# A change to a kernel

A Trainium2 kernel in raw Bass. Each change is traced through the code before it is run; then its result is given, and at the end why.

## The inputs

From the reference program:

~~~python
kernel_name = 'mk_conv_attn_hybrid_d2_conv_nchw512_r4_4c7895'
~~~

The reference program's inputs, by name, type and shape:

~~~text
x: float32 [4, 128, 16, 16]
L0_conv_wq: float32 [16, 128]
L0_conv_bq: float32 [16]
L0_conv_wk: float32 [16, 128]
L0_conv_bk: float32 [16]
L0_conv_wv: float32 [128, 128]
L0_conv_bv: float32 [128]
L0_conv_gamma: float32 [1]
L1_attn_Wk: float32 [128, 128]
L1_attn_Wq: float32 [128, 128]
L1_attn_Wv: float32 [128, 128]
L1_ffn_gate_w: float32 [8, 128]
L1_ffn_w1: float32 [8, 512, 128]
L1_ffn_b1: float32 [8, 512]
L1_ffn_w2: float32 [8, 128, 512]
L1_ffn_b2: float32 [8, 128]
~~~

## The kernel

This version passes the check below. Parts that the changes do not touch are left out, as marked.

~~~python
import numpy as np
import concourse.bass as bass
from concourse import mybir
from concourse.alu_op_type import AluOpType as ALU
from contextlib import ExitStack
B, C, H, W = 4, 128, 16, 16
TOK = H * W
T = B * TOK
HALF = T // 2
NHALF = T // HALF
C8 = C // 8
QK = 32 + C8
HEADS, DK = 8, 16
E, HID = 8, 512
MT = HID // 128
W2N = 2
J = W // W2N
KQ, K4 = 4, 4
TILES = HALF // 128
EPS = 1e-5
GR, HR = 4, 4
BIG = 1e38
RSQRT_MAGIC = float(0x5F3759DF - (1 << 22))
ID0, AVG0, ONE0, MASK0, INDEX0, CONSTS = 0, 128, 256, 320, 323, 331
def hybrid_program(nc, x_in, x_kh_in_dram, convw, convb, bv, gamma, attw, gate, w12, b1, b2, consts, out):
    f32, f32r, i32 = mybir.dt.float32, mybir.dt.float32r, mybir.dt.int32
    ACT = mybir.ActivationFunctionType
    AX = mybir.AxisListType
    scratch = nc.dram_tensor("attn_scratch", (KQ, 128, K4 * J * W), f32, kind="Internal").ap()
    with ExitStack() as ctx:
        def sb(name, shape, dt=f32):
            return ctx.enter_context(nc.sbuf_tensor(name, shape, dt))
        def sem(name):
            return ctx.enter_context(nc.semaphore(name))
        cst = sb("cst", [128, CONSTS])
        ident, avg = cst[:, ID0:ID0 + 128], cst[:, AVG0:AVG0 + 128]
        ones_par = cst[:, ONE0:ONE0 + 64].rearrange("p (g c) -> p g c", g=2)
        lo_mask, hi_mask, row16 = (cst[:, c:c + 1] for c in (MASK0, MASK0 + 1, MASK0 + 2))
        index = cst[:, INDEX0:INDEX0 + E]
        convw_sb = sb("convw_sb", [128, QK + C])
        convb_sb = sb("convb_sb", [QK, 2])
        bv_sb = sb("bv_sb", [128, C])
        gamma_sb = sb("gamma_sb", [128, 1])
        attw_sb = sb("attw_sb", [128, 5 * 128])
        gate_sb = sb("gate_sb", [128, E])
        b2_sb = sb("b2_sb", [E, 128])
        raw = [sb(f"raw{s}", [128, 2 * HID]) for s in range(2)]
        b1c = [sb(f"b1c{s}", [128, MT]) for s in range(2)]
        wst = [[sb(f"wst{s}_{n}", [128, HID], f32r) for n in ("w1h", "w1l", "w2h", "w2l")] for s in range(2)]
        x_sb = sb("x_sb", [128, T])
        t1 = sb("t1", [128, T])
        t2 = sb("t2", [128, T])
        xn = sb("xn", [128, T])
        dev = sb("dev", [128, T])
        sq = sb("sq", [128, T])
        table = sb("table", [1, 2])
        combB = sb("combB", [128, NHALF, E, HALF])
        room = combB[:, :, :, :].rearrange("p a e t -> p (a e t)")
        A = room[:, 0:2048].rearrange("p (k j v) -> p k j v", k=W, j=J)
        S = room[:, 2048:4096].rearrange("p (q j k v) -> p q j k v", q=KQ, j=J, k=K4)
        AT = room[:, 4096:6144].rearrange("p (t n) -> p t n", t=2)
# ... lines 62 to 83 left out
        comb = sb("comb", [128, NHALF, TILES, E])
        combT = sb("combT", [E, T])
        x2h = sb("x2h", [128, T], f32r)
        x2l = sb("x2l", [128, T], f32r)
        G = sb("G", [128, GR, HALF])
        hh = [sb(f"hh{i}", [128, HALF], f32r) for i in range(HR)]
        hl = [sb(f"hl{i}", [128, HALF], f32r) for i in range(HR)]
        part = sb("part", [128, 2, HALF])
        PS = ctx.enter_context(nc.psum_tensor("PS", [128, 8, 512], f32))
# ... lines 93 to 98 left out
        vT_done, vT_ready, energy_done = sem("vT_done"), sem("vT_ready"), sem("energy_done")
        cmax_ready, shifted, exp_ready = sem("cmax_ready"), sem("shifted"), sem("exp_ready")
        csum_ready, crcp_ready, A_ready = sem("csum_ready"), sem("crcp_ready"), sem("A_ready")
        A_out = [sem(f"A_out{i}") for i in range(KQ)]
        AT_in = [sem(f"AT_in{i}") for i in range(KQ)]
        conv_done, t1_ready = sem("conv_done"), sem("t1_ready")
        table_loaded = sem("table_loaded")
        mean_done, dev_ready, sq_ready = sem("mean_done"), sem("dev_ready"), sem("sq_ready")
        var_done, spread_done, rstd_ready, xn_ready = sem("var_done"), sem("spread_done"), sem("rstd_ready"), sem("xn_ready")
        qkv_done, hi_ready, lo_ready = sem("qkv_done"), sem("hi_ready"), sem("lo_ready")
        v_done, v_ready, vzero = sem("v_done"), sem("v_ready"), sem("vzero")
        raw_done, max_ready, q1_ready = sem("raw_done"), sem("max_ready"), sem("q1_ready")
        nmT_done, nmT_ready = sem("nmT_done"), sem("nmT_ready")
        score_done, prob_ready, pv_done = sem("score_done"), sem("prob_ready"), sem("pv_done")
        rcp_ready, att_ready, t2_ready = sem("rcp_ready"), sem("att_ready"), sem("t2_ready")
        logits_done, x2h_ready, x2l_ready = sem("logits_done"), sem("x2h_ready"), sem("x2l_ready")
        gstep, gap_ready, gexp_ready, comb_ready = sem("gstep"), sem("gap_ready"), sem("gexp_ready"), sem("comb_ready")
        onehot_ready, gsum_ready, grcp_ready = sem("onehot_ready"), sem("gsum_ready"), sem("grcp_ready")
        combT_done, combT_ready, bias_done, acc_ready = sem("combT_done"), sem("combT_ready"), sem("bias_done"), sem("acc_ready")
        combB_done, combB_ready = sem("combB_done"), sem("combB_ready")
        wlo1_ready, wlo2_ready, up_done, gelu_done = sem("wlo1_ready"), sem("wlo2_ready"), sem("up_done"), sem("gelu_done")
        hh_ready, hl_ready, down_done = sem("hh_ready"), sem("hl_ready"), sem("down_done")
        part_ready, acc_done, out_sent = sem("part_ready"), sem("acc_done"), sem("out_sent")
        block = ctx.enter_context(nc.Block())
        def cols(p):
            return slice(p * HALF, (p + 1) * HALF)
        RAW_SLOTS = [[(4, 5), (6, 7)], [(5,), (6,), (7,)]]
        SCORE_SLOTS = [[(0, 1), (2, 3)], [(4,), (5,), (6,)]]
        PV_BANK = [6, 7, 7, 7]
        SLOTS = [4 // len(RAW_SLOTS[p][0]) for p in range(NHALF)]
        def slots_before(p, n):
            return 4 * sum(SLOTS[:p]) + n * SLOTS[p]
        VISITS = NHALF * E
        LAG = 3
        FREE = 12
        WEIGH_LAG = 8
        MEAN_BANK = [0, 4, 4, 4]
        VAR_BANK = [1, 5, 5, 5]
        QK_BANK = [0, 1, 2, 3]
        V_BANK = [4, 6]
        U_BANK, Y_BANK, GATE_BANK = (0, 1), (2, 3), 4
        GATING = [0, 32]
        RAW0, RAW_STEPS, SCORES, UNIT_STEPS, ATTEND_LAST, NORM = 1, 12, 14, 3, 24, 27
        G_LOGITS, G_ORDER, G_EXP, G_WEIGHTS, G_ROWS, G_BIAS, G_SPREAD = 0, 1, 3, 3, 5, 6, 7
        LAST_UNIT = 7
        def raw_slots(n):
            n -= RAW0
            if n < 0 or n >= RAW_STEPS:
                return []
            slots = TILES * SLOTS[1]
            return [(TILES + r // SLOTS[1], r % SLOTS[1])
                    for r in range(n * slots // RAW_STEPS, (n + 1) * slots // RAW_STEPS)]
        def scores_unit(n):
            u, rest = divmod(n - SCORES, UNIT_STEPS)
            return 4 + u if rest == 0 and 0 <= u < 4 else None
        def attend_unit(n):
            return LAST_UNIT if n == ATTEND_LAST else scores_unit(n - UNIT_STEPS) if n < ATTEND_LAST else None
        def spread_experts(g):
            return range(E)[2 * (g - G_SPREAD):2 * (g - G_SPREAD + 1)] if g >= G_SPREAD else []
        @block.sync
        def _(sp):
            for p in range(NHALF):
                sp.dma_start(x_sb[:, cols(p)], x_in[:, cols(p)]).then_inc(x_in_s[p], 16)
            sp.dma_start(x_kh[:, :], x_kh_in_dram).then_inc(x_kh_in, 16)
            sp.dma_start(attw_sb[:, :], attw).then_inc(attw_in, 16)
            def visit_weights(k, s):
                e = k % E if isinstance(k, int) else k - E
                if not (isinstance(k, int) and k < 2):
                    sp.wait_ge(wlo2_ready, k - 1)
                sp.dma_start(raw[s][:, :], w12[bass.ds(e, 1), :, :].rearrange("a p n -> (a p) n")).then_inc(w_in[s], 16)
                if not (isinstance(k, int) and k < 2):
                    sp.wait_ge(gelu_done, MT * (k - 1))
                sp.dma_start(b1c[s][:, :], b1[bass.ds(e, 1), :, :].rearrange("a p n -> (a p) n")).then_inc(b1_in[s], 16)
            for k in range(2):
                visit_weights(k, k)
            for q in range(KQ):
                sp.wait_ge(A_ready, q + 1)
                sp.dma_start(scratch[q], A[:, q * K4:(q + 1) * K4, :, :].rearrange("p k j v -> p (k j v)"))\
                    .then_inc(A_out[q], 16)
            for q in range(KQ):
                sp.wait_ge(A_out[q], 16)
                src = scratch[q].rearrange("(bw h) (k r) -> (h k) bw r", h=H, k=K4)
                dst = AT[64 * (q % 2):64 * (q % 2) + 64, q // 2, :].rearrange("p (bw r) -> p bw r", bw=2 * B)
                sp.dma_start(dst, src).then_inc(AT_in[q], 16)
            for k in range(2, FREE):
                visit_weights(k, k % 2)
            with sp.Fori(FREE // 2, VISITS // 2) as i:
                for s in range(2):
                    visit_weights(2 * i + s, s)
            for p in range(NHALF):
                sp.wait_ge(acc_done, E * (p + 1))
                sp.dma_start(out[:, cols(p)], t2[:, cols(p)]).then_inc(out_sent, 16)
            sp.wait_ge(out_sent, 16 * NHALF)
        @block.gpsimd
        def _(pool):
            nc.gpsimd.memset(vpad[:, :, :, :], 0.0).then_inc(vzero, 1)
            nc.gpsimd.memset(nmx[:, :, :, :], 0.0).then_inc(vzero, 1)
            for q in range(KQ):
                pool.wait_ge(crcp_ready, q + 1)
                a = A[:, q * K4:(q + 1) * K4, :, :].rearrange("p k j v -> p (k j) v")
                nc.gpsimd.tensor_tensor(a, a, crcp[:, q, :].unsqueeze(2).broadcast_to([128, K4 * J, W]), ALU.mult)\
                    .then_inc(A_ready, 1)
            def low_weights(k, s, n):
                pool.wait_ge((whi1_ready, whi2_ready)[n], k + 1)
                nc.gpsimd.tensor_tensor(wst[s][2 * n + 1][:, :], raw[s][:, n * HID:(n + 1) * HID],
                                        wst[s][2 * n][:, :].bitcast(f32), ALU.subtract)\
                    .then_inc((wlo1_ready, wlo2_ready)[n], 1)
            def accumulate(k, s, p):
                pool.wait_ge(part_ready, k + 1)
                if isinstance(k, int) and k % E == 0:
                    pool.wait_ge(acc_ready, p + 1)
                if not (isinstance(k, int) and k == 0):
                    pool.wait_ge(acc_done, k)
                nc.gpsimd.tensor_tensor(t2[:, cols(p)], t2[:, cols(p)], part[:, s, :], ALU.add).then_inc(acc_done, 1)
            for k in range(2):
                low_weights(k, k, 0)
                low_weights(k, k, 1)
            for k in range(1, FREE):
                if k > 1:
                    low_weights(k, k % 2, 0)
                    low_weights(k, k % 2, 1)
                if k >= 3:
                    accumulate(k - 3, (k - 3) % 2, (k - 3) // E)
            for k in range(FREE, E + 4):
                low_weights(k, k % 2, 0)
                low_weights(k, k % 2, 1)
                accumulate(k - 3, (k - 3) % 2, (k - 3) // E)
            with pool.Fori((E + 4) // 2, VISITS // 2) as i:
                for s in range(2):
                    low_weights(2 * i + s, s, 0)
                    low_weights(2 * i + s, s, 1)
                    accumulate(2 * i + s - 3, 1 - s, 1)
            for k in range(VISITS - 3, VISITS):
                accumulate(k, k % 2, 1)
        @block.scalar
        def _(act):
            act.dma_start(convw_sb[:, :], convw).then_inc(convw_in, 16)
            act.dma_start(convb_sb[:, :], convb).then_inc(convw_in, 16)
            act.dma_start(bv_sb[:, :], bv.partition_broadcast(128)).then_inc(bv_in, 16)
            act.dma_start(gamma_sb[:, :], gamma.partition_broadcast(128)).then_inc(bv_in, 16)
            act.dma_start(cst[:, :], consts).then_inc(cst_in, 16)
            act.dma_start(gate_sb[:, :], gate).then_inc(cst_in, 16)
            act.dma_start(b2_sb[:, :], b2).then_inc(cst_in, 16)
            act.wait_ge(convw_in, 32)
            for p in range(NHALF):
                act.wait_ge(proj_done, p + 1)
                for b in range(2):
                    nc.scalar.activation(
                        cq[:, (2 * p + b) * TOK:(2 * p + b + 1) * TOK].rearrange("c (j w h) -> c h w j", j=J, w=W2N),
                        PS[0:C8, p, b * TOK:(b + 1) * TOK].rearrange("c (h w j) -> c h w j", h=H, w=W2N),
                        ACT.Identity, bias=convb_sb[0:C8, 0:1]).then_inc(cq_ready, 1)
            for q in range(KQ):
                act.wait_ge(shifted, q + 1)
                nc.scalar.activation(A[:, q * K4:(q + 1) * K4, :, :].rearrange("p k j v -> p j k v"), S[:, q],
                                     ACT.Exp).then_inc(exp_ready, 1)
            act.wait_ge(cst_in, 48)
            def load_table(function):
                nc.scalar.activation(table[0:1, 0:1], cst[0:1, 0:1], function).then_inc(table_loaded, 1)
            def norm_square(n):
                act.wait_ge(dev_ready, n + 1)
                nc.scalar.activation(sq[:, cols(n % 2)], dev[:, cols(n % 2)], ACT.Square).then_inc(sq_ready, 1)
            def high_weights(k, s, n):
                if n == 0:
                    act.wait_ge(w_in[s], 8 * (k - s) + 16)
                if not (isinstance(k, int) and k < 2):
                    act.wait_ge((up_done, down_done)[n], MT * (k - 1))
                nc.scalar.activation(wst[s][2 * n][:, :], raw[s][:, n * HID:(n + 1) * HID], ACT.Copy)\
                    .then_inc((whi1_ready, whi2_ready)[n], 1)
            def high_part(p, n):
                g = n % 2
                act.wait_ge(qkv_done, 4 * p + n + 1)
                if n < 2:
                    nc.scalar.activation(kh[g][:, cols(p)], PS[:, QK_BANK[n], :], ACT.Copy).then_inc(hi_ready, 1)
                else:
                    if p:
                        act.wait_ge(lo_ready, n + 1)
                    nc.scalar.activation(qh[g][:, :], PS[:, QK_BANK[n], :], ACT.Copy).then_inc(hi_ready, 1)
                    nc.scalar.activation(q1[g][:, cols(p)], PS[:, QK_BANK[n], :], ACT.Identity, scale=hi_mask,
                                         bias=row16).then_inc(q1_ready, 1)
            def exps(u, s):
                p = u // 4
                banks = SCORE_SLOTS[p][(SLOTS[p] * (u % 4) + s) % len(SCORE_SLOTS[p])]
                w = len(banks)
                act.wait_ge(score_done, slots_before(p, u % 4) + s + 1)
                if u >= 2:
                    act.wait_ge(pv_done, u - 1)
                nc.scalar.activation(probs[:, u % 2, w * s:w * s + w, :, :].rearrange("p a b c -> p (a b c)"),
                                     PS[:, banks[0]:banks[0] + w, :].rearrange("p a b -> p (a b)"), ACT.Exp,
                                     scale=DK ** -0.5).then_inc(prob_ready, 1)
            def gate_exp(p):
                act.wait_ge(gap_ready, p + 1)
                nc.scalar.activation(g_exp[:, :], g_gap[:, :], ACT.Exp).then_inc(gexp_ready, 1)
            def comb_copy(p, e):
                act.wait_ge(combB_done, p * E + e + 1)
                nc.scalar.activation(combB[:, p, e, :], PS[:, GATE_BANK, :], ACT.Copy).then_inc(combB_ready, 1)
            def gelu(n, k, s):
                if s % MT == 0:
                    act.wait_ge(b1_in[s // MT], 8 * (k - s // MT) + 16)
                act.wait_ge(up_done, n + 1)
                if not (isinstance(n, int) and n < GR):
                    act.wait_ge(hl_ready, n - GR + 1)
                bias = b1c[s // MT][:, s % MT:s % MT + 1]
                nc.scalar.activation(G[:, s % GR, :], PS[:, U_BANK[s % 2], :], ACT.Gelu, bias=bias)\
                    .then_inc(gelu_done, 1)
            for k in range(2):
# ... lines 304 to 319 left out
            for n in range(MT * FREE):
# ... lines 321 to 325 left out
                if n == NORM:
                    norm_square(3)
                if k and n % MT == 0:
                    high_weights(k + 1, (k + 1) % 2, 0)
                if k and n % MT == MT - 1:
                    high_weights(k + 1, (k + 1) % 2, 1)
                for p in range(NHALF):
                    g = n - GATING[p]
                    if g == G_EXP:
                        gate_exp(p)
                    for e in spread_experts(g):
                        comb_copy(p, e)
            def gelus(i, last):
                for s in range(2 * MT):
                    k = 2 * i + s // MT
                    gelu(2 * MT * i + s, k, s)
                    if not (last and s >= MT):
                        if s % MT == 0:
                            high_weights(k + 1, 1 - s // MT, 0)
                        if s % MT == MT - 1:
                            high_weights(k + 1, 1 - s // MT, 1)
            with act.Fori(FREE // 2, VISITS // 2 - 1) as i:
                gelus(i, False)
            gelus(VISITS // 2 - 1, True)
        @block.vector
        def _(dve):
            dve.wait_ge(convw_in, 32)
            for p in range(NHALF):
                dve.wait_ge(proj_done, p + 1)
                nc.vector.tensor_scalar(ck[:, cols(p)], PS[32:QK, p, :], convb_sb[32:QK, 1:2], None, ALU.add)\
                    .then_inc(ck_ready, 1)
            dve.wait_ge(bv_in, 32)
            for i in range(2):
                dve.wait_ge(vT_done, i + 1)
                nc.vector.tensor_tensor(vT[:, 4 * i:4 * i + 4, :],
                                        PS[:, 4 + i, :].rearrange("p (a c) -> p a c", c=C),
                                        bv_sb[:, :].unsqueeze(1).broadcast_to([128, 4, C]), ALU.add).then_inc(vT_ready, 1)
            def shift(q):
                e = PS[:, q, :].rearrange("p (j k v) -> p j k v", j=J, k=K4)
                dve.wait_ge(energy_done, q + 1)
                nc.vector.tensor_reduce(cmax[:, q], e, AX.X, ALU.max).then_inc(cmax_ready, 1)
                dve.wait_ge(cmax_ready, q + 1)
                nc.vector.tensor_tensor(S[:, q], e, cmax[:, q].unsqueeze(3).broadcast_to([128, J, K4, W]),
                                        ALU.subtract).then_inc(shifted, 1)
            def sums(q):
                dve.wait_ge(exp_ready, q + 1)
                nc.vector.tensor_reduce(csum[:, q], A[:, q * K4:(q + 1) * K4, :, :].rearrange("p k j v -> p (k j) v"),
                                        AX.X, ALU.add).then_inc(csum_ready, 1)
                dve.wait_ge(csum_ready, q + 1)
                nc.vector.reciprocal(crcp[:, q], csum[:, q]).then_inc(crcp_ready, 1)
# ... lines 376 to 381 left out
            def conv_add(p):
                dve.wait_ge(conv_done, 2 * (p + 1))
                if p == 0:
                    for q in range(NHALF):
                        dve.wait_ge(x_in_s[q], 16)
                nc.vector.scalar_tensor_tensor(
                    t1[:, cols(p)].rearrange("p (b n) -> p b n", b=2), PS[:, 4 + 2 * p:6 + 2 * p, 0:TOK],
                    gamma_sb[:, 0:1], x_sb[:, cols(p)].rearrange("p (b n) -> p b n", b=2),
                    ALU.mult, ALU.add).then_inc(t1_ready, 1)
            steps = [0]
            def then(ins):
                steps[0] += 1
                ins.then_inc(gstep, 1)
                dve.wait_ge(gstep, steps[0])
            def norm_dev(n):
                src = (t1, t2)[n // 2]
                dve.wait_ge(mean_done, n + 1)
                nc.vector.tensor_tensor(dev[:, cols(n % 2)], src[:, cols(n % 2)], PS[:, MEAN_BANK[n], :],
                                        ALU.subtract).then_inc(dev_ready, 1)
            def norm_rstd(n):
                dve.wait_ge(var_done, n + 1)
                then(nc.vector.tensor_scalar(nv[:, :], PS[:, VAR_BANK[n], 0:TILES], 0.5, 0.5 * EPS, ALU.mult, ALU.add))
                then(nc.vector.tensor_scalar(ny[:, :].bitcast(i32), nv[:, :].bitcast(i32), -0.5, RSQRT_MAGIC,
                                             ALU.mult, ALU.add))
                for k in range(3):
                    then(nc.vector.tensor_tensor(na[:, :], ny[:, :], ny[:, :], ALU.mult))
                    then(nc.vector.scalar_tensor_tensor(na[:, :], na[:, :], -1.0, nv[:, :], ALU.mult, ALU.mult))
                    last = nc.vector.scalar_tensor_tensor(ny[:, :], na[:, :], 1.5, ny[:, :], ALU.add, ALU.mult)
                    if k < 2:
                        then(last)
                last.then_inc(rstd_ready, 1)
            def norm_out(n):
                dve.wait_ge(spread_done, n + 1)
                nc.vector.tensor_tensor(xn[:, cols(n % 2)], dev[:, cols(n % 2)], PS[:, VAR_BANK[n], :],
                                        ALU.mult).then_inc(xn_ready, 1)
            def low_part(p, n):
                g = n % 2
                dve.wait_ge(hi_ready, 4 * p + n + 1)
                if n < 2:
                    nc.vector.tensor_tensor(kl[g][:, cols(p)], PS[:, QK_BANK[n], :], kh[g][:, cols(p)].bitcast(f32),
                                            ALU.subtract).then_inc(lo_ready, 1)
                else:
                    dve.wait_ge(q1_ready, 2 * p + g + 1)
                    nc.vector.scalar_tensor_tensor(qs[g][:, cols(p)], qh[g][:, :].bitcast(f32), lo_mask,
                                                   PS[:, QK_BANK[n], :], ALU.mult, ALU.add).then_inc(lo_ready, 1)
            def values(p):
                dve.wait_ge(v_done, p + 1)
                dst = vpad[:, TILES * p:TILES * (p + 1), :, :].rearrange("p t h c -> p (t h c)")\
                    .rearrange("p (th r) -> p th r", r=64)
                src = PS[:, V_BANK[p], :].rearrange("p (th r) -> p th r", r=32)
                for par in range(2):
                    nc.vector.tensor_copy(dst[:, :, 48 * par:48 * par + DK], src[:, :, DK * par:DK * (par + 1)])\
                        .then_inc(v_ready, 1)
            def raw_max(t, s):
                p = t // TILES
                n = slots_before(p, t % TILES) + s
                banks = RAW_SLOTS[p][(n - slots_before(p, 0)) % len(RAW_SLOTS[p])]
                w = len(banks)
                dve.wait_ge(raw_done, n + 1)
                cols16 = nmx[:, :, t, :].rearrange("p g (j c) -> p j g c", c=32)[:, w * s:w * s + w, :, DK]
                nc.vector.tensor_reduce(cols16, PS[:, banks[0]:banks[0] + w, :].rearrange("p b (g m) -> p b g m", g=2),
                                        AX.X, ALU.max, negate=True).then_inc(max_ready, 1)
            def max_rows(p):
                for g in range(2):
                    dve.wait_ge(nmT_done, 2 * p + g + 1)
                    nc.vector.tensor_tensor(kl[g][:, cols(p)], kl[g][:, cols(p)].bitcast(f32), PS[:, 4 + g, :],
                                            ALU.add).then_inc(nmT_ready, 1)
            def attend(b):
                tok = slice(b * TOK, (b + 1) * TOK)
                dve.wait_ge(pv_done, 2 * (b + 1))
                nc.vector.reciprocal(att[:, b % 2, :], PS[:, PV_BANK[b], TOK:2 * TOK]).then_inc(rcp_ready, 1)
                dve.wait_ge(rcp_ready, b + 1)
                nc.vector.tensor_tensor(att[:, b % 2, :], PS[:, PV_BANK[b], 0:TOK], att[:, b % 2, :], ALU.mult)                    .then_inc(att_ready, 1)
                dve.wait_ge(att_ready, b + 1)
                nc.vector.tensor_tensor(t2[:, tok], t1[:, tok], att[:, b % 2, :], ALU.add).then_inc(t2_ready, 1)
            def split_x2(p):
                dve.wait_ge(xn_ready, NHALF + p + 1)
                nc.vector.tensor_copy(x2h[:, cols(p)], xn[:, cols(p)]).then_inc(x2h_ready, 1)
                dve.wait_ge(x2h_ready, p + 1)
                nc.vector.tensor_tensor(x2l[:, cols(p)], xn[:, cols(p)], x2h[:, cols(p)].bitcast(f32), ALU.subtract)\
                    .then_inc(x2l_ready, 1)
            def spread(v):
                return v.unsqueeze(2).broadcast_to([128, TILES, E])
            def top_logits(p):
                dve.wait_ge(logits_done, p + 1)
                for t in range(TILES):
                    last = nc.vector.max(g_top[:, t, :], PS[:, GATE_BANK, t * E:(t + 1) * E])
                then(last)
            def top_experts(p):
                for t in range(TILES):
                    last = nc.vector.max_index(g_at[:, t, :], g_top[:, t, :], PS[:, GATE_BANK, t * E:(t + 1) * E])
                then(last)
                nc.vector.tensor_tensor(g_gap[:, :], g_top[:, :, 1], g_top[:, :, 0], ALU.subtract)\
                    .then_inc(gap_ready, 1)
                for k, onehot in enumerate((g_oh1, g_oh2)):
                    nc.vector.tensor_tensor(onehot[:, :, :], index.unsqueeze(1).broadcast_to([128, TILES, E]),
                                            spread(g_at[:, :, k]), ALU.is_equal).then_inc(onehot_ready, 1)
            def top_weights(p):
                dve.wait_ge(gexp_ready, p + 1)
                dve.wait_ge(onehot_ready, 2 * (p + 1))
                nc.vector.tensor_scalar(g_sum[:, :], g_exp[:, :], 1.0, None, ALU.add).then_inc(gsum_ready, 1)
                then(nc.vector.tensor_tensor(g_oh2[:, :, :], g_oh2[:, :, :], spread(g_exp[:, :]), ALU.mult))
                dve.wait_ge(gsum_ready, p + 1)
                nc.vector.reciprocal(g_rcp[:, :], g_sum[:, :]).then_inc(grcp_ready, 1)
                then(nc.vector.tensor_tensor(g_oh1[:, :, :], g_oh1[:, :, :], g_oh2[:, :, :], ALU.add))
                dve.wait_ge(grcp_ready, p + 1)
                nc.vector.tensor_tensor(comb[:, p], g_oh1[:, :, :], spread(g_rcp[:, :]), ALU.mult)\
                    .then_inc(comb_ready, 1)
            def comb_rows(p):
                dve.wait_ge(combT_done, p + 1)
                nc.vector.tensor_copy(combT[:, cols(p)], PS[0:E, GATE_BANK, :]).then_inc(combT_ready, 1)
            def bias_sum(p):
                dve.wait_ge(bias_done, p + 1)
                nc.vector.tensor_tensor(t2[:, cols(p)], t2[:, cols(p)], PS[:, GATE_BANK, :], ALU.add).then_inc(acc_ready, 1)
            def parts(n, s):
                dve.wait_ge(gelu_done, n + 1)
                if not (isinstance(n, int) and n < HR):
                    dve.wait_ge(down_done, n - HR + 1)
                nc.vector.tensor_copy(hh[s % HR][:, :], G[:, s % GR, :]).then_inc(hh_ready, 1)
                dve.wait_ge(hh_ready, n + 1)
                nc.vector.tensor_tensor(hl[s % HR][:, :], G[:, s % GR, :], hh[s % HR][:, :].bitcast(f32), ALU.subtract)\
                    .then_inc(hl_ready, 1)
            def weigh(k, s):
                dve.wait_ge(down_done, MT * (k + 1))
                if isinstance(k, int):
                    if k < 2:
                        dve.wait_ge(combB_ready, k + 1)
                    else:
                        dve.wait_ge(acc_done, k - 1)
                        dve.wait_ge(combB_ready, k + 1)
                    weights = combB[:, k // E, k % E, :]
                else:
                    dve.wait_ge(acc_done, k - 1)
                    weights = combB[:, 1, bass.ds(k - E, 1), :].rearrange("p a t -> p (a t)")
                nc.vector.tensor_tensor(part[:, s, :], PS[:, Y_BANK[s], :], weights, ALU.mult).then_inc(part_ready, 1)
            conv_add(0)
            norm_dev(0)
            conv_add(1)
            norm_rstd(0)
            norm_out(0)
            for n in range(4):
                low_part(0, n)
            dve.wait_ge(vzero, 2)
            values(0)
# ... lines 526 to 542 left out
            for n in range(MT * FREE):
# ... lines 544 to 554 left out
                parts(n, n % (2 * MT))
                if n >= WEIGH_LAG and n % MT == 0:
                    k = (n - WEIGH_LAG) // MT
                    weigh(k, k % 2)
                for p in range(NHALF):
                    g = n - GATING[p]
                    if g == G_LOGITS:
                        top_logits(p)
                    if g == G_ORDER:
                        top_experts(p)
                    if g == G_WEIGHTS:
                        top_weights(p)
                    if g == G_ROWS:
                        comb_rows(p)
                    if g == G_BIAS:
                        bias_sum(p)
                if n == RAW0 + RAW_STEPS:
                    max_rows(1)
            with dve.Fori(FREE // 2, VISITS // 2) as i:
                for s in range(2 * MT):
                    parts(2 * MT * i + s, s)
                    if s % MT == 0:
                        weigh(2 * i + s // MT - WEIGH_LAG // MT, s // MT)
            for k in range(VISITS - WEIGH_LAG // MT, VISITS):
                weigh(k, k % 2)
        @block.tensor
        def _(pe):
            mm = nc.tensor.matmul
            pe.wait_ge(convw_in, 32)
            for p in range(NHALF):
                pe.wait_ge(x_in_s[p], 16)
                mm(PS[0:QK, p, :], convw_sb[:, 0:QK], x_sb[:, cols(p)], start=True, stop=True).then_inc(proj_done, 1)
            pe.wait_ge(x_kh_in, 16)
            for b in range(B):
# ... lines 589 to 595 left out
            pe.wait_ge(cq_ready, B)
            pe.wait_ge(ck_ready, NHALF)
            for q in range(KQ):
                for j in range(J):
# ... lines 600 to 605 left out
            def conv_apply(b, kt):
                last = mm(PS[:, 4 + b, 0:TOK], vT[:, 2 * b + kt, :], AT[:, kt, b * TOK:(b + 1) * TOK],
                          start=(kt == 0), stop=(kt == 1))
                if kt:
                    last.then_inc(conv_done, 1)
            def norm_mean(n):
                p = n % 2
                pe.wait_ge((t1_ready, t2_ready)[n // 2], 2 * (p + 1) if n // 2 else p + 1)
                if n == 1:
                    pe.wait_ge(nmT_ready, 2)
                mm(PS[:, MEAN_BANK[n], :], avg, (t1, t2)[n // 2][:, cols(p)], start=True, stop=True)\
                    .then_inc(mean_done, 1)
            def norm_var(n):
                pe.wait_ge(sq_ready, n + 1)
                for t in range(TILES):
                    last = mm(PS[:, VAR_BANK[n], t:t + 1],
                              sq[:, n % 2 * HALF + t * 128:n % 2 * HALF + (t + 1) * 128], avg[:, 0:1],
                              start=True, stop=True)
                last.then_inc(var_done, 1)
            def norm_spread(n):
                pe.wait_ge(rstd_ready, n + 1)
                for t in range(TILES):
                    last = nc.tensor.transpose(PS[:, VAR_BANK[n], t * 128:(t + 1) * 128],
                                               ny[:, t:t + 1].broadcast_to([128, 128]), ident)
                last.then_inc(spread_done, 1)
            def project(p, n):
                if n == 0:
                    pe.wait_ge(xn_ready, p + 1)
                mm(PS[:, QK_BANK[n], :], attw_sb[:, n * 128:(n + 1) * 128], xn[:, cols(p)], start=True, stop=True)\
                    .then_inc(qkv_done, 1)
            def project_v(p):
                for t in range(TILES):
                    last = mm(PS[:, V_BANK[p], t * 128:(t + 1) * 128],
                              xn[:, p * HALF + t * 128:p * HALF + (t + 1) * 128],
                              attw_sb[:, 512:640], start=True, stop=True)
                last.then_inc(v_done, 1)
            def head_rows(j):
                return slice(32 * j, 32 * j + 32)
            def raw_scores(t, s):
# ... lines 645 to 656 left out
                for a, bank in enumerate(banks):
                    j = len(banks) * s + a
                    for g in range(2):
                        last = mm(PS[:, bank, g * TOK:(g + 1) * TOK], kh[g][head_rows(j), t * 128:(t + 1) * 128],
                                  qs[g][head_rows(j), b * TOK:(b + 1) * TOK], start=True, stop=True)
                last.then_inc(raw_done, 1)
            def max_transpose(p):
                pe.wait_ge(max_ready, slots_before(p, 4))
                if p:
                    pe.wait_ge(combB_ready, E)
                for g in range(2):
                    for t in range(TILES):
                        last = nc.tensor.transpose(PS[:, 4 + g, t * 128:(t + 1) * 128], nmx[:, g, TILES * p + t, :],
                                                   ident)
                    last.then_inc(nmT_done, 1)
            def scores(u, s):
                b, g, p = u // 2, u % 2, u // 4
                pe.wait_ge(nmT_ready, 4 if p else g + 1)
                n = slots_before(p, u % 4) + s
                if n - len(SCORE_SLOTS[p]) >= slots_before(p, 0):
# ... lines 677 to 688 left out
            def attend(u, sums):
                b, g, p = u // 2, u % 2, u // 4
                if not sums:
                    pe.wait_ge(prob_ready, slots_before(p, u % 4 + 1))
                    if g == 0 and b >= 1 and PV_BANK[b] == PV_BANK[b - 1]:
                        pe.wait_ge(t2_ready, b)
                for mt in range(2):
                    for j in range(4):
                        wt = ones_par[:, g, :] if sums else vpad[:, 2 * b + mt, 2 * j + g, :]
                        last = mm(PS[head_rows(j), PV_BANK[b], sums * TOK:(sums + 1) * TOK], wt,
                                  probs[:, u % 2, j, mt, :], start=(not sums and g == 0 and mt == 0),
                                  stop=(g == 1 and mt == 1), skip_group_check=True)
                if sums:
                    last.then_inc(pv_done, 1)
            def logits(p):
                pe.wait_ge(xn_ready, NHALF + p + 1)
                for t in range(TILES):
                    last = mm(PS[:, GATE_BANK, t * E:(t + 1) * E], xn[:, p * HALF + t * 128:p * HALF + (t + 1) * 128],
                              gate_sb[:, :], start=True, stop=True)
                last.then_inc(logits_done, 1)
            def comb_rows(p):
                pe.wait_ge(comb_ready, p + 1)
                for t in range(TILES):
                    last = nc.tensor.transpose(PS[0:E, GATE_BANK, t * 128:(t + 1) * 128], comb[:, p, t, :], ident)
                last.then_inc(combT_done, 1)
            def bias_product(p):
                pe.wait_ge(combT_ready, p + 1)
                mm(PS[:, GATE_BANK, :], b2_sb[:, :], combT[:, cols(p)], start=True, stop=True).then_inc(bias_done, 1)
            def comb_spread(p, e):
                pe.wait_ge(*((combB_ready, p * E + e) if e else (acc_ready, p + 1)))
                for t in range(TILES):
                    last = nc.tensor.transpose(PS[:, GATE_BANK, t * 128:(t + 1) * 128],
                                               comb[:, p, t, e:e + 1].broadcast_to([128, 128]), ident)
                last.then_inc(combB_done, 1)
            def up(n, k, s):
                w, m = wst[s // MT], s % MT
                p = k // E if isinstance(k, int) else 1
                if m == 0:
                    pe.wait_ge(wlo1_ready, k + 1)
                if not (isinstance(n, int) and n < 2):
                    pe.wait_ge(gelu_done, n - 1)
                if isinstance(n, int) and n % (MT * E) == 0:
                    pe.wait_ge(x2l_ready, p + 1)
                if isinstance(n, int) and n == 0:
                    pe.wait_ge(lo_ready, 8)
                o, ms = PS[:, U_BANK[s % 2], :], slice(m * 128, (m + 1) * 128)
                mm(o, w[0][:, ms], x2h[:, cols(p)], start=True, stop=False)
                mm(o, w[0][:, ms], x2l[:, cols(p)], start=False, stop=False)
                mm(o, w[1][:, ms], x2h[:, cols(p)], start=False, stop=True).then_inc(up_done, 1)
            def down(n, k, s):
                w, m = wst[s // MT], s % MT
                if m == 0:
                    pe.wait_ge(wlo2_ready, k + 1)
                    if not (isinstance(k, int) and k < 2):
                        pe.wait_ge(part_ready, k - 1)
                pe.wait_ge(hl_ready, n + 1)
                o, ms = PS[:, Y_BANK[s // MT], :], slice(m * 128, (m + 1) * 128)
                mm(o, w[2][:, ms], hh[s % HR][:, :], start=(m == 0), stop=False)
                mm(o, w[3][:, ms], hh[s % HR][:, :], start=False, stop=False)
                mm(o, w[2][:, ms], hl[s % HR][:, :], start=False, stop=(m == MT - 1)).then_inc(down_done, 1)
            pe.wait_ge(cst_in, 48)
            for kt in range(2):
# ... lines 751 to 791 left out
            for n in range(MT * FREE):
# ... lines 793 to 797 left out
                up(n, n // MT, n % (2 * MT))
                if scores_unit(n):
                    scores(scores_unit(n), 3)
                for p in range(NHALF):
                    g = n - GATING[p]
                    if g == G_LOGITS:
                        logits(p)
                    if g == G_ROWS:
                        comb_rows(p)
                    if g == G_BIAS:
                        bias_product(p)
                    for e in spread_experts(g)[:1]:
                        comb_spread(p, e)
                if n == RAW0 + RAW_STEPS:
                    max_transpose(1)
                if n == NORM:
                    norm_mean(3)
                if n >= LAG:
                    down(n - LAG, (n - LAG) // MT, (n - LAG) % (2 * MT))
                for p in range(NHALF):
                    for e in spread_experts(n - GATING[p])[1:]:
                        comb_spread(p, e)
                if attend_unit(n):
                    attend(attend_unit(n), 0)
                    attend(attend_unit(n), 1)
                if n == NORM + 1:
                    norm_var(3)
                if n == NORM + 2:
                    norm_spread(3)
            with pe.Fori(FREE // 2, VISITS // 2) as i:
                for s in range(2 * MT):
# ... lines 829 to 833 left out
def kernel(**inputs):
# ... lines 835 to 837 left out
    def by_parity(w):
        w = w.reshape(C, HEADS // 2, 2, 1, DK).transpose(0, 2, 1, 3, 4)
        return np.broadcast_to(w, (C, 2, HEADS // 2, 2, DK)).reshape(C, 256)
# ... lines 841 to 849 left out
    arrays = {
# ... lines 851 to 854 left out
        "convb": np.stack([np.pad(a["L0_conv_bq"], (0, 32)), np.pad(a["L0_conv_bk"], (32, 0))], axis=1),
        "bv": a["L0_conv_bv"],
        "gamma": a["L0_conv_gamma"],
        "attw": np.concatenate([by_parity(a["L1_attn_Wk"]), by_parity(a["L1_attn_Wq"]), a["L1_attn_Wv"]], axis=1),
        "gate": a["L1_ffn_gate_w"].T,
        "w12": np.concatenate([a["L1_ffn_w1"].transpose(0, 2, 1),
                               a["L1_ffn_w2"].reshape(E, C, MT, 128).transpose(0, 3, 2, 1).reshape(E, 128, HID)],
                              axis=2),
        "b1": a["L1_ffn_b1"].reshape(E, MT, 128).transpose(0, 2, 1),
        "b2": a["L1_ffn_b2"],
        "consts": consts,
    }
    arrays = {k: np.ascontiguousarray(v) for k, v in arrays.items()}
    nc = bacc.Bacc("TRN2", target_bir_lowering=False, num_devices=1)
    args = [nc.dram_tensor(k, v.shape, mybir.dt.from_np(v.dtype), kind="ExternalInput").ap()
            for k, v in arrays.items()]
    out = nc.dram_tensor("out", (C, T), mybir.dt.float32, kind="ExternalOutput").ap()
    hybrid_program(nc, *args, out)
    r = run_bass_kernel_spmd(nc, [arrays], core_ids=[0])
    return r.results[0]["out"].reshape(C, B, H, W).transpose(1, 0, 2, 3)
~~~

## The check

Each version is built for the chip and then run in the instruction-level simulator with its race detector on. The run must end, and the outputs must be finite and agree with the reference within bounds. A version can fail by a data race, a semaphore race, a deadlock, NaN or inf, wrong values, a read of memory that it has not written, or a refusal by the build. The simulator fills memory that was never written with NaN and refuses most reads of bytes that still belong to an earlier tile. The race detector takes semaphore waits and drains, with what follows from them, as order. Queue order serves between TensorE's matmuls and transposes, except in the row-tile case below; on another engine it does not order a compute instruction's write after an earlier compute instruction's read, whatever the distance. It also counts as data races, when nothing orders them, two engines on one PSUM bank and 32-partition quadrant, reads included; two matmuls from different row tiles of one tiling mode into one bank and quadrant; and two Pool instructions in which different Q7 cores both read or both write the same 16 partitions, the cores being counted from each operand's start partition. A wait on an engine's compute instruction covers its earlier compute instructions. Most reads of SBUF or PSUM bytes last written under another tensor's name are refused, padding included.

## Change 1, to the kernel above

~~~diff
--- before.py
+++ after.py
@@ -27,6 +27,7 @@
     ACT = mybir.ActivationFunctionType
     AX = mybir.AxisListType
     scratch = nc.dram_tensor("attn_scratch", (KQ, 128, K4 * J * W), f32, kind="Internal").ap()
+    comb_rows_dram = nc.dram_tensor("comb_rows", (NHALF, E, HALF), f32, kind="Internal").ap()
     with ExitStack() as ctx:
         def sb(name, shape, dt=f32):
             return ctx.enter_context(nc.sbuf_tensor(name, shape, dt))
@@ -43,7 +44,7 @@
         gamma_sb = sb("gamma_sb", [128, 1])
         attw_sb = sb("attw_sb", [128, 5 * 128])
         gate_sb = sb("gate_sb", [128, E])
-        b2_sb = sb("b2_sb", [E, 128])
+        b2_sb = sb("b2_sb", [128, E])
         raw = [sb(f"raw{s}", [128, 2 * HID]) for s in range(2)]
         b1c = [sb(f"b1c{s}", [128, MT]) for s in range(2)]
         wst = [[sb(f"wst{s}_{n}", [128, HID], f32r) for n in ("w1h", "w1l", "w2h", "w2l")] for s in range(2)]
@@ -114,8 +115,8 @@
         logits_done, x2h_ready, x2l_ready = sem("logits_done"), sem("x2h_ready"), sem("x2l_ready")
         gstep, gap_ready, gexp_ready, comb_ready = sem("gstep"), sem("gap_ready"), sem("gexp_ready"), sem("comb_ready")
         onehot_ready, gsum_ready, grcp_ready = sem("onehot_ready"), sem("gsum_ready"), sem("grcp_ready")
-        combT_done, combT_ready, bias_done, acc_ready = sem("combT_done"), sem("combT_ready"), sem("bias_done"), sem("acc_ready")
-        combB_done, combB_ready = sem("combB_done"), sem("combB_ready")
+        combT_done, combT_ready, comb_out = sem("combT_done"), sem("combT_ready"), sem("comb_out")
+        combB_in = [sem(f"combB_in{i}") for i in range(E // 2)]
         wlo1_ready, wlo2_ready, up_done, gelu_done = sem("wlo1_ready"), sem("wlo2_ready"), sem("up_done"), sem("gelu_done")
         hh_ready, hl_ready, down_done = sem("hh_ready"), sem("hl_ready"), sem("down_done")
         part_ready, acc_done, out_sent = sem("part_ready"), sem("acc_done"), sem("out_sent")
@@ -139,7 +140,8 @@
         U_BANK, Y_BANK, GATE_BANK = (0, 1), (2, 3), 4
         GATING = [0, 32]
         RAW0, RAW_STEPS, SCORES, UNIT_STEPS, ATTEND_LAST, NORM = 1, 12, 14, 3, 24, 27
-        G_LOGITS, G_ORDER, G_EXP, G_WEIGHTS, G_ROWS, G_BIAS, G_SPREAD = 0, 1, 3, 3, 5, 6, 7
+        G_LOGITS, G_ORDER, G_EXP, G_WEIGHTS, G_ROWS = 0, 1, 3, 3, 5
+        COMB_AFTER = [2, 10]
         LAST_UNIT = 7
         def raw_slots(n):
             n -= RAW0
@@ -153,8 +155,6 @@
             return 4 + u if rest == 0 and 0 <= u < 4 else None
         def attend_unit(n):
             return LAST_UNIT if n == ATTEND_LAST else scores_unit(n - UNIT_STEPS) if n < ATTEND_LAST else None
-        def spread_experts(g):
-            return range(E)[2 * (g - G_SPREAD):2 * (g - G_SPREAD + 1)] if g >= G_SPREAD else []
         @block.sync
         def _(sp):
             for p in range(NHALF):
@@ -180,8 +180,18 @@
                 src = scratch[q].rearrange("(bw h) (k r) -> (h k) bw r", h=H, k=K4)
                 dst = AT[64 * (q % 2):64 * (q % 2) + 64, q // 2, :].rearrange("p (bw r) -> p bw r", bw=2 * B)
                 sp.dma_start(dst, src).then_inc(AT_in[q], 16)
+            def comb_everywhere(p):
+                sp.wait_ge(combT_ready, p + 1)
+                sp.dma_start(comb_rows_dram[p], combT[:, cols(p)]).then_inc(comb_out, 16)
+                sp.wait_ge(comb_out, 16 * (p + 1))
+                for i in range(E // 2):
+                    sp.dma_start(combB[:, p, 2 * i:2 * i + 2, :].rearrange("p e t -> p (e t)"),
+                                 comb_rows_dram[p, 2 * i:2 * i + 2, :].rearrange("e t -> (e t)").partition_broadcast(128))\
+                        .then_inc(combB_in[i], 16)
             for k in range(2, FREE):
                 visit_weights(k, k % 2)
+                if k in COMB_AFTER:
+                    comb_everywhere(COMB_AFTER.index(k))
             with sp.Fori(FREE // 2, VISITS // 2) as i:
                 for s in range(2):
                     visit_weights(2 * i + s, s)
@@ -205,8 +215,6 @@
                     .then_inc((wlo1_ready, wlo2_ready)[n], 1)
             def accumulate(k, s, p):
                 pool.wait_ge(part_ready, k + 1)
-                if isinstance(k, int) and k % E == 0:
-                    pool.wait_ge(acc_ready, p + 1)
                 if not (isinstance(k, int) and k == 0):
                     pool.wait_ge(acc_done, k)
                 nc.gpsimd.tensor_tensor(t2[:, cols(p)], t2[:, cols(p)], part[:, s, :], ALU.add).then_inc(acc_done, 1)
@@ -288,9 +296,6 @@
             def gate_exp(p):
                 act.wait_ge(gap_ready, p + 1)
                 nc.scalar.activation(g_exp[:, :], g_gap[:, :], ACT.Exp).then_inc(gexp_ready, 1)
-            def comb_copy(p, e):
-                act.wait_ge(combB_done, p * E + e + 1)
-                nc.scalar.activation(combB[:, p, e, :], PS[:, GATE_BANK, :], ACT.Copy).then_inc(combB_ready, 1)
             def gelu(n, k, s):
                 if s % MT == 0:
                     act.wait_ge(b1_in[s // MT], 8 * (k - s // MT) + 16)
@@ -333,8 +338,6 @@
                     g = n - GATING[p]
                     if g == G_EXP:
                         gate_exp(p)
-                    for e in spread_experts(g):
-                        comb_copy(p, e)
             def gelus(i, last):
                 for s in range(2 * MT):
                     k = 2 * i + s // MT
@@ -490,9 +493,6 @@
             def comb_rows(p):
                 dve.wait_ge(combT_done, p + 1)
                 nc.vector.tensor_copy(combT[:, cols(p)], PS[0:E, GATE_BANK, :]).then_inc(combT_ready, 1)
-            def bias_sum(p):
-                dve.wait_ge(bias_done, p + 1)
-                nc.vector.tensor_tensor(t2[:, cols(p)], t2[:, cols(p)], PS[:, GATE_BANK, :], ALU.add).then_inc(acc_ready, 1)
             def parts(n, s):
                 dve.wait_ge(gelu_done, n + 1)
                 if not (isinstance(n, int) and n < HR):
@@ -504,16 +504,17 @@
             def weigh(k, s):
                 dve.wait_ge(down_done, MT * (k + 1))
                 if isinstance(k, int):
-                    if k < 2:
-                        dve.wait_ge(combB_ready, k + 1)
-                    else:
+                    if k % E % 2 == 0:
+                        dve.wait_ge(combB_in[k % E // 2], 16 * (k // E + 1))
+                    if k >= 2:
                         dve.wait_ge(acc_done, k - 1)
-                        dve.wait_ge(combB_ready, k + 1)
-                    weights = combB[:, k // E, k % E, :]
+                    bias, weights = b2_sb[:, k % E:k % E + 1], combB[:, k // E, k % E, :]
                 else:
                     dve.wait_ge(acc_done, k - 1)
+                    bias = b2_sb[:, bass.ds(k - E, 1)]
                     weights = combB[:, 1, bass.ds(k - E, 1), :].rearrange("p a t -> p (a t)")
-                nc.vector.tensor_tensor(part[:, s, :], PS[:, Y_BANK[s], :], weights, ALU.mult).then_inc(part_ready, 1)
+                nc.vector.scalar_tensor_tensor(part[:, s, :], PS[:, Y_BANK[s], :], bias, weights, ALU.add, ALU.mult)\
+                    .then_inc(part_ready, 1)
             conv_add(0)
             norm_dev(0)
             conv_add(1)
@@ -566,10 +567,10 @@
                         top_weights(p)
                     if g == G_ROWS:
                         comb_rows(p)
-                    if g == G_BIAS:
-                        bias_sum(p)
                 if n == RAW0 + RAW_STEPS:
                     max_rows(1)
+            for i in range(E // 2):
+                dve.wait_ge(combB_in[i], 16 * NHALF)
             with dve.Fori(FREE // 2, VISITS // 2) as i:
                 for s in range(2 * MT):
                     parts(2 * MT * i + s, s)
@@ -663,7 +664,7 @@
             def max_transpose(p):
                 pe.wait_ge(max_ready, slots_before(p, 4))
                 if p:
-                    pe.wait_ge(combB_ready, E)
+                    pe.wait_ge(combT_ready, 1)
                 for g in range(2):
                     for t in range(TILES):
                         last = nc.tensor.transpose(PS[:, 4 + g, t * 128:(t + 1) * 128], nmx[:, g, TILES * p + t, :],
@@ -711,15 +712,6 @@
                 for t in range(TILES):
                     last = nc.tensor.transpose(PS[0:E, GATE_BANK, t * 128:(t + 1) * 128], comb[:, p, t, :], ident)
                 last.then_inc(combT_done, 1)
-            def bias_product(p):
-                pe.wait_ge(combT_ready, p + 1)
-                mm(PS[:, GATE_BANK, :], b2_sb[:, :], combT[:, cols(p)], start=True, stop=True).then_inc(bias_done, 1)
-            def comb_spread(p, e):
-                pe.wait_ge(*((combB_ready, p * E + e) if e else (acc_ready, p + 1)))
-                for t in range(TILES):
-                    last = nc.tensor.transpose(PS[:, GATE_BANK, t * 128:(t + 1) * 128],
-                                               comb[:, p, t, e:e + 1].broadcast_to([128, 128]), ident)
-                last.then_inc(combB_done, 1)
             def up(n, k, s):
                 w, m = wst[s // MT], s % MT
                 p = k // E if isinstance(k, int) else 1
@@ -804,19 +796,10 @@
                         logits(p)
                     if g == G_ROWS:
                         comb_rows(p)
-                    if g == G_BIAS:
-                        bias_product(p)
-                    for e in spread_experts(g)[:1]:
-                        comb_spread(p, e)
-                if n == RAW0 + RAW_STEPS:
-                    max_transpose(1)
                 if n == NORM:
                     norm_mean(3)
                 if n >= LAG:
                     down(n - LAG, (n - LAG) // MT, (n - LAG) % (2 * MT))
-                for p in range(NHALF):
-                    for e in spread_experts(n - GATING[p])[1:]:
-                        comb_spread(p, e)
                 if attend_unit(n):
                     attend(attend_unit(n), 0)
                     attend(attend_unit(n), 1)
@@ -861,7 +844,7 @@
                                a["L1_ffn_w2"].reshape(E, C, MT, 128).transpose(0, 3, 2, 1).reshape(E, 128, HID)],
                               axis=2),
         "b1": a["L1_ffn_b1"].reshape(E, MT, 128).transpose(0, 2, 1),
-        "b2": a["L1_ffn_b2"],
+        "b2": a["L1_ffn_b2"].T,
         "consts": consts,
     }
     arrays = {k: np.ascontiguousarray(v) for k, v in arrays.items()}
~~~

### Trace

1. The hunks, in order.
- New DRAM tensor `comb_rows_dram`, shape (2, 8, 512), f32.
- `b2_sb` goes from [8, 128] to [128, 8].
- Semaphores `bias_done`, `acc_ready`, `combB_done` and `combB_ready` go; `comb_out` and `combB_in[0..3]` come.
- `G_BIAS` and `G_SPREAD` go; `COMB_AFTER = [2, 10]` comes; `spread_experts` goes.
- SP gains `comb_everywhere(p)`: `combT` to DRAM, then four broadcast loads into `combB[:, p]`.
- Pool's `accumulate` loses its wait on `acc_ready`.
- ScalarE loses `comb_copy` and its calls.
- VectorE loses `bias_sum`; `weigh` becomes a `scalar_tensor_tensor` with `b2_sb` as scalar and waits on `combB_in`; four waits are added before its Fori.
- TensorE: `max_transpose` waits on `combT_ready` 1 instead of `combB_ready` 8; `bias_product` and `comb_spread` go; in the n loop their calls and also `if n == RAW0 + RAW_STEPS:` / `max_transpose(1)` are deleted.
- The host passes `b2` transposed.

2. The b2 operand. The host array is now [128, 8], the tile [128, 8], and the DMA `act.dma_start(b2_sb[:, :], b2)` matches. Is it loaded before VectorE reads it? `cst_in` reaches 48 only with all three loads landed, TensorE has `pe.wait_ge(cst_in, 48)` ahead of its norm work, and VectorE's `dve.wait_ge(mean_done, n + 1)` follows from that. `b2_sb[:, k % E:k % E + 1]` is a [128, 1] fp32 pointer scalar. The instruction has one PSUM tensor input, bank `Y_BANK[s]`, and one SBUF tensor input, `weights`; the Trainium skill's PSUM page allows at most one PSUM tensor input to VectorE. All operands start at partition 0. Legal.

3. The arithmetic of `weigh`. Formerly the bias entered as the sum over e of comb[e]·b2[e], and each expert added y·comb. Now each expert adds (y + b2[e])·comb. The sums are equal, so removing `bias_sum` loses nothing in value.

4. The DMA for p = 0. Who writes `combT`? VectorE `comb_rows(0)` at n = 0 + 5 = 5, incrementing `combT_ready` to 1. SP waits for 1, stores [8, 512] to `comb_rows_dram[0]`, waits for `comb_out` 16, then loads. The full 16 means that the store has landed, as the skill's DMA page states. Each load gives 1024 elements per partition: 2·512 on the destination, 2·512 on the source, broadcast over 128. `combB_in[i]` reaches 16 for p = 0.

5. What lay in those bytes? `combB[:, 0]` is room columns 0 to 4095, exactly `A` and `S`. `A` is read by SP's own scratch stores, and SP waits `A_out[q]` for each. `S` is read by the exponentials on ScalarE, and VectorE waits `exp_ready` in `sums`, before step n = 5. The views belong to the one tensor `combB`. Closed for p = 0.

6. Could `combB_in[i]` be met by the wrong load? VectorE waits 16 in `weigh(0)`, `weigh(2)`, `weigh(4)`, `weigh(6)`, at n = 8, 16, 24, 32. The p = 1 load waits `combT_ready` 2, which VectorE produces at n = 32 + 5 = 37. All four waits precede it in VectorE's order, so no p = 1 increment is in flight with them. For `comb_out`, the second store is issued after the wait for 16. Closed.

7. Does SP block itself before `comb_everywhere(0)`? `visit_weights(2, 0)` waits `wlo2_ready` 1 and `gelu_done` 4. ScalarE does gelus 0 to 3 with `hl_ready` not needed for n below 4, and `up` 0 to 3 need no combB. VectorE reaches n = 5 and TensorE transposes comb at n = 5. At n = 8, `weigh(0)` needs `combB_in[0]`, which SP supplies without any later VectorE step. No cycle here.

8. Pool's removed `acc_ready`. The first `accumulate` of p = 0 reads and writes `t2[:, 0:512]`. Its `part_ready` 1 comes from VectorE after its `attend` writes of that half, since a wait on an engine's compute instruction covers its earlier compute instructions. The order holds without the bias.

9. The wait changed in `max_transpose`: `pe.wait_ge(combT_ready, 1)`. Its purpose is that bank 4 be free of the gating of half 0: the last user is now VectorE's `combT` copy at n = 5. That guards bank 4 adequately wherever the function runs for p = 1.

10. Where does it run for p = 1? The diff deletes, in the TensorE loop,
`if n == RAW0 + RAW_STEPS:`
`max_transpose(1)`,
with n = 1 + 12 = 13, and no added line calls it. Is it moved to another place? Every `+` line of the TensorE part is the one wait inside the function. The left-out ranges 751 to 791 and 793 to 797 are parts that the change does not touch, so no new call appears in them; in the passing code a second call for half 1 there would repeat the transposes. The call is dropped along with the neighbouring `comb_spread` lines.

11. Who depends on it? VectorE still has
`if n == RAW0 + RAW_STEPS:`
`max_rows(1)`,
and for g = 0 that is `dve.wait_ge(nmT_done, 2 * p + g + 1)`, which is `nmT_done` >= 3. The printed increments of `nmT_done` are only in `max_transpose`, `last.then_inc(nmT_done, 1)`, once per g. The half 0 call gives 2. The value stays at 2 and VectorE halts at n = 13.

12. Followed on the other queues. TensorE comes to n = 14, where `scores_unit(14)` is 4 + 0 = 4; `scores(4, …)` starts with `pe.wait_ge(nmT_ready, 4 if p else g + 1)`, needing 4, while `nmT_ready` is incremented only in `max_rows`, so it stays at 2. ScalarE then lacks `score_done` 9, Pool lacks `part_ready`, and SP lacks `acc_done` 8. Nothing can release VectorE: no other instruction raises `nmT_done`. The bodies of `scores` and `raw_scores` are partly left out, but VectorE's wait needs neither.

13. Remaining places, briefly. The p = 1 load covers room columns 4096 to 8191, including `AT` and the part defined in lines left out, but it waits for `combT_ready` 2 at n = 37, which is never reached. The Fori's `bass.ds(k - E, 1)` on `b2_sb` is likewise never reached. Up to n = 13, bank 4 is used by logits, the comb transpose and VectorE's reads, chained by `logits_done`, `comb_ready` and `combT_done`; the raw scores of half 1 use banks 5 to 7. No race shows before the halt.

14. Weighing. The broadcast path, bias fold and semaphore counts of half 0 hold. The one certain fault is on every schedule: `nmT_done` stops at 2 while VectorE waits for 3. The run is expected to stop with all engines waiting, before any output is sent.

Verdict before the run: it deadlocks (chance of passing: 3 in 100).

### Result

The version deadlocked.

~~~text
DeadlockException: Deadlock detected!
simulate(): machine quiescent with 38 timeline(s) still parked — deadlock:
  core 0 I-1045: parked on SemWait { wait: SyncWait { sync_type: semaphore, id: 152, ant_name: Some("nmT_done"), wait_mode: sem_ge_imm, wait_value: Some(3), wait_reg: None }, receive_overhead_ns: 7 }
  core 0 I-2021: parked on SemWait { wait: SyncWait { sync_type: semaphore, id: 153, ant_name: Some("nmT_ready"), wait_mode: sem_ge_imm, wait_value: Some(4), wait_reg: None }, receive_overhead_ns: 29 }
~~~

## Trying a fix

Steps 10 to 12 found it. I-1045, waiting for `nmT_done` 3, is VectorE's `max_rows(1)`; I-2021, waiting for `nmT_ready` 4, is TensorE's `scores(4, …)`. The deleted call `max_transpose(1)` must return before `norm_mean(3)`, under its changed wait. The message names only these two of 38 timelines.

~~~diff
--- before.py
+++ after.py
@@ -797,4 +797,6 @@
                     if g == G_ROWS:
                         comb_rows(p)
+                if n == RAW0 + RAW_STEPS:
+                    max_transpose(1)
                 if n == NORM:
                     norm_mean(3)
~~~

At n = 13 the restored call raises `nmT_done` to 3 and 4, so `max_rows(1)` can bring `nmT_ready` to 4. Its waits on `max_ready` and `combT_ready` 1 need only earlier work. What now runs for the first time is the half 1 broadcast over `AT` and left-out views, and the `b2_sb` scalar with a register offset in the Fori. Counts of 32 on each `combB_in` agree, so a pass is likely. Chance of passing: 84 in 100.

The patched version passed the check.

The run confirms that the restored call ends the deadlock and that nothing it hid fails in the simulator; the patched version was not run on a chip. The patch cures the fault and gives up no part of the change. The cause's "must return before `norm_mean(3)`" is too strong: after `down` in the same step would also do, because `down(10)` needs only steps before `max_rows(1)`. The printed lines show no other place to mend.

## Why change 1 failed

The deciding rule comes from the code: a semaphore wait is met only if enough increments are issued, and here no instruction in the program supplies the third. Before the change, the call for half 1 in TensorE's step loop issued the third and fourth ahead of `scores` for unit 4.

A chip would be harmed too: the wait is unsatisfiable on any schedule, and the Trainium skill's page on debugging hangs names unsatisfiable semaphore waits as a cause of hangs.

The trace in hindsight. The verdict of a deadlock was right. Step 10 decided it, by noticing that no added line calls `max_transpose(1)`; steps 11 and 12 gave both values that the message prints.

Step 12 is loose about SP, which stops well before its wait for `acc_done` 8. With TensorE halted at n = 14, `gelu_done` reaches at most 15, and `visit_weights(5, 1)` waits for 16. It is wrong about Pool, which does not stop for `part_ready`: `accumulate(1)` needs 2, and `weigh(1)` at n = 12 gives that. Pool stops before it, in `low_weights(4, 0, 1)`, which waits for `whi2_ready` 5; ScalarE issues that only at its step 15, which it cannot finish without `up_done` 16. Step 10 argued about the left-out ranges 751 to 791 and 793 to 797 as untouched by the change; the deadlock settles that no call for half 1 stood there.

The pass of the patched version settles in the simulator the matters that steps 9 and 13 looked at before the halt: bank 4 after `combT_ready` 1, the half 1 broadcast into `combB`, and `bass.ds(k - E, 1)` on `b2_sb`.

To carry over. When a change deletes calls, check each deleted call's semaphore increments against the waits that remain on every engine, counting the total still issued against the largest value waited for.
